# A change to a kernel

A Trainium2 kernel in raw Bass. Each change is traced through the code before it is run; then its result is given, and at the end why.

## The inputs

From the reference program:

~~~python
kernel_name = 'mk_perceiver_d1_seqx_r2_a6c956'
~~~

The reference program's inputs, by name, type and shape:

~~~text
x: float32 [8, 64, 512]
ctx_1024: float32 [8, 1601, 512]
L0_xattn_Wq: float32 [512, 512]
L0_xattn_bq: float32 [512]
L0_xattn_Wk: float32 [512, 512]
L0_xattn_bk: float32 [512]
L0_xattn_Wv: float32 [512, 512]
L0_xattn_bv: float32 [512]
L0_xattn_ln_gamma: float32 [512]
L0_xattn_ln_beta: float32 [512]
L0_attn_q_weight: float32 [512, 16, 32]
L0_attn_v_weight: float32 [512, 16, 32]
L0_attn_out_w: float32 [512, 512]
L0_attn_out_b: float32 [512]
L0_ffn_w_q: float32 [512, 512]
L0_ffn_w_k: float32 [512, 512]
L0_ffn_w_gate: float32 [512, 64]
L0_ffn_value_experts: float32 [8, 8, 512, 64]
L0_ffn_output_experts: float32 [8, 8, 64, 512]
~~~

## The kernel

This version passes the check below. Parts that the changes do not touch are left out, as marked.

~~~python
from contextlib import ExitStack
from math import sqrt
import concourse.bass as bass
from concourse import mybir
F32 = mybir.dt.float32
F32R = mybir.dt.float32r
BF16 = mybir.dt.bfloat16
ALU = mybir.AluOpType
ACT = mybir.ActivationFunctionType
AX_X = mybir.AxisListType.X
P = 128
MASKED = -1e30
LN_EPS = 1e-5
def perceiver_block(nc, a, out):
    B, S, D = a["x"].shape
# ... lines 16 to 34 left out
    with ExitStack() as ctx:
        def sb(name, shape, dt=F32):
            return ctx.enter_context(nc.sbuf_tensor(name, shape, dt))
        def sem(name):
            return ctx.enter_context(nc.semaphore(name))
# ... lines 40 to 48 left out
        kv = sb("kv", [P, B, D])
# ... lines 50 to 65 left out
        cb = sb("cb", [P, KC, P])
        scol = sb("scol", [P, KC, 4 * B])
        halves = sb("halves", [P, 48])
        hm4 = sb("hm4", [P, 4])
        which = sb("which", [P, 32])
        batch_of = sb("batch_of", [P, B])
        ones = sb("ones", [P, 1])
        blank = sb("blank", [P, D], BF16)
        expo = sb("expo", [P, NT])
        stats = sb("stats", [P, NT, 6])
        mv = sb("mv", [P, NT, 2])
        vareps = sb("vareps", [P, NT])
        rstd = sb("rstd", [P, NT])
        negmax = sb("negmax", [P, 2, H2])
        rz = sb("rz", [P, 2, H2])
        esum = sb("esum", [P, 2, H2])
        erec = sb("erec", [P, 2, H2])
        gamma, beta, out_b = par[:, 0, :], kv[:, B - 1, :], par[:, 2, :]
        cross = par
        g32f, ghf, glf = (t[:, :, :].rearrange("p k n -> p (k n)") for t in (g32, gh, gl))
        left, right, srow = raw[:, 12, :], raw[:, 11, :], raw[:, 10, :]
        row_terms = psum_tmp[:, :].rearrange("p (c j g q) -> p c j g q", c=KC, j=4, q=8)
        wv_again = raw[:, 4:8, :]
        wv_raw = sx[:, 4:8, :]
        z = sx[:, 0:4, :]
        tmp = raw[:, 9:11, :]
        wg_raw = raw[:, 8, :].rearrange("p (k n) -> p k n", n=P)
        wg_hi = hi[:, 8, :].rearrange("p (k n) -> p k n", n=P)
        wg_lo = lo[:, 8, :].rearrange("p (k n) -> p k n", n=P)
        sxf = sx[:, :, :].rearrange("p b d -> p (b d)")
        vv = sxf[:, 0:NG * H1 * (D1 + 1)].rearrange("p (g h d) -> p g h d", g=NG, h=H1)
        vals = sxf[:, 0:NT * D].rearrange("p (i h e) -> p i h e", i=NT, h=H2)
        gmT = sxf[0:H2 * NE, 3136:3136 + N]
        oT = xn
        gate_rep = [wk, g32]
        o_buf = [mb, qT]
        gm_rows = nc.dram_tensor("gm_rows", [H2 * NE, N], F32).ap()
        ering = sxf[:, 2112:2112 + 2 * D].rearrange("p (r n) -> p r n", r=2)
        gateT = sxf[:, 3136:3136 + N]
        gsc = raw[:, 11, :].rearrange("p (r n) -> p r n", r=2)
        gates = gsc[:, 0, :]
        gsel = gsc[:, 1, :]
        gm = sxf[:, 3648:3648 + NT * H2 * NE]
        tie = sb("tie", [P, NT * H2 * NE])
        gmax = sb("gmax", [P, NT * H2])
        ps = ctx.enter_context(nc.psum_tensor("ps", [P, 8, 512], F32))
        acc, mir = ps[:, 0:3, :], ps[:, 3:6, :]
        bank = [ps[:, n, :] for n in range(8)]
        ld_x, ld_qv, ld_wq, ld_wv, ld_wk, ld_par, ld_beta = (sem(s) for s in ("ld_x", "ld_qv", "ld_wq", "ld_wv", "ld_wk", "ld_par", "ld_beta"))
        ld_ctx = [sem(f"ld_ctx{c}") for c in range(CH + 1)]
        ld_first, ld_second = sem("ld_first"), sem("ld_second")
        first_hi, first_lo = sem("first_hi"), sem("first_lo")
        ld_bk, ld_bv, ld_wv2, ld_wg = (sem(s) for s in ("ld_bk", "ld_bv", "ld_wv2", "ld_wg"))
        ld_w = [sem("ld_w0"), sem("ld_w1")]
        consts, bfconst, blank_set = sem("consts"), sem("bfconst"), sem("blank_set")
        c_mm, c_done, ld_bq = sem("c_mm"), sem("c_done"), sem("ld_bq")
        s_stats, s_aggr, s_var, s_rstd, s_norm = (
            [sem(f"{s}{n}") for n in range(4)] for s in ("s_stats", "s_aggr", "s_var", "s_rstd", "s_norm"))
        xT_mm, xT_hi, xT_lo = sem("xT_mm"), sem("xT_hi"), sem("xT_lo")
        w_hi, w_lo, wq_low = sem("w_hi"), sem("w_lo"), sem("wq_low")
        q_mm, q_done = sem("q_mm"), sem("q_done")
        ctx_hi, ctx_lo, ctx_sum, sum_out = (sem(s) for s in ("ctx_hi", "ctx_lo", "ctx_sum", "sum_out"))
        gram_mm, cr_act, cr_dve, g_up, mir_mm, g_add, gt_mm, gh_done, gl_done = (
            sem(s) for s in ("gram_mm", "cr_act", "cr_dve", "g_up", "mir_mm", "g_add", "gt_mm", "gh_done", "gl_done"))
        m_mm, m_done, kv_mm, kv_done = (sem(s) for s in ("m_mm", "m_done", "kv_mm", "kv_done"))
        half_ones, s_mm, srow_done, sT_mm, s_done, r_mm, pick_done = (
            sem(s) for s in ("half_ones", "s_mm", "srow_done", "sT_mm", "s_done", "r_mm", "pick_done"))
        bk_near, rk_near, rv_sum, right_near, rb_done, r2_mm, r2_dve, r2_act = (
            sem(s) for s in ("bk_near", "rk_near", "rv_sum", "right_near", "rb_done", "r2_mm", "r2_dve", "r2_act"))
        att_mm, y_done, xb_done, z_done, x1_done, ob_done = (
            sem(s) for s in ("att_mm", "y_done", "xb_done", "z_done", "x1_done", "ob_done"))
        qq_done, vv_mm, vv_done, samepos_done = (sem(s) for s in ("qq_done", "vv_mm", "vv_done", "samepos_done"))
        d_mm, d_add, d_exp, sqb_mm, row_done, d_rec, nv_mm, nv_done, vv_ones = (
            sem(s) for s in ("d_mm", "d_add", "d_exp", "sqb_mm", "row_done", "d_rec", "nv_mm", "nv_done", "vv_ones"))
        lg_mm, mx_done, nm_done, e_done, eT_mm, eT_done = (
            sem(s) for s in ("lg_mm", "mx_done", "nm_done", "e_done", "eT_mm", "eT_done"))
        pT_mm, pT_hi, pT_lo, op_mm, x2_done = (sem(s) for s in ("pT_mm", "pT_hi", "pT_lo", "op_mm", "x2_done"))
        k_done, wg_hi_done, wg_lo_done, gl_mm, gT_done, gl2_mm, ge_done, g_step, gm_done = (
            sem(s) for s in ("k_done", "wg_hi_done", "wg_lo_done", "gl_mm", "gT_done", "gl2_mm", "ge_done", "g_step", "gm_done"))
        gmT_mm, gmT_done, gm_stored = (sem(s) for s in ("gmT_mm", "gmT_done", "gm_stored"))
        ld_rep = [sem("ld_rep0"), sem("ld_rep1")]
# ... lines 147 to 152 stand in the diff
        def blocks(w):
            return w.rearrange("(k p) n -> p k n", p=P)
        def half(h):
            return slice(4 * h, 4 * h + 4)
        def parts(e):
            return NT * (e + 1) if e < 2 else 2 * NT + e - 1
        def of_tile(i):
            return slice(i * P, (i + 1) * P)
        def by_batch(t):
            return t.rearrange("p k (b q) -> p k b q", q=S)
        def vq_bank():
            return bank[7][:, 2 * P:3 * P]
        def num_tile(i):
            pair_of_banks = ps[:, 2 * (i // 2):2 * (i // 2) + 2, 2 * P * (i % 2):2 * P * (i % 2) + 2 * P]
            return pair_of_banks.rearrange("p b (k q) -> p k b q", q=S)
        def chunk(c):
            return (slice(ROWS * c, ROWS * c + ROWS), P) if c < CH else (slice(CH * ROWS, CH * ROWS + 1), REM)
        def upper(t, bank_step):
            return t[:, 0:3 * bank_step].rearrange("p (m n) -> p m n", m=3)[:, :, 0:3 * P]
        def last_block(t):
            return t[:, 15 * P:16 * P]
        def lower(t):
            return t[:, P:16 * P].rearrange("p (m n) -> p m n", m=3)[:, :, 2 * P:4 * P]
        def xT_bank(n, k):
            return (6 + k % 2, (1, 2, 4, 5)[k], k)[n]
        def pair_base(n, h):
            return KC * (2 * n - 1) + KC * h
        def q2_bank(c):
            return bank[(7, 6, 4, 5)[c]]
        def q1_bank(c):
            return bank[(3, 0, 6, 7)[c]]
        def vv_bank(g):
            return bank[(6, 7, 3, 7)[g]]
        def norm_bank(c):
            return bank[(3, 0)[c // 2]]
        def att_bank(i):
            return bank[(5, 0, 3, 7)[i]]
        def head_block(t, c, j):
            return t[D1 * j:D1 * j + D1, D1 * c:D1 * c + D1]
        def by_head_of(t):
            return t.rearrange("p (c j d) -> p c j d", j=4, d=D1)
        def spread_heads(t):
            return t[:, 0:P].rearrange("p (c d) -> p c d", d=D1).unsqueeze(2).broadcast_to([P, KC, 4, D1])
        near_heads = headmask[:, :].rearrange("p (j d) -> p j d", d=D1).unsqueeze(1).broadcast_to([P, KC, 4, D1])
        def right_of(b):
            return raw[:, 4 + b, :] if b < B - 1 else psum_tmp[:, :]
        groups = ((0, 2), (2, 4), (4, 7))
        def group_bank(n):
            return bank[(1, 2, 4)[n]][:, 0:P * (groups[n][1] - groups[n][0])]
        def by_tile(t):
            return t.rearrange("p (c j d) -> p c j d", j=4, d=D1)
        def near4(rows):
            return hm4[rows, :].unsqueeze(1).unsqueeze(3).broadcast_to([rows.stop - rows.start, KC, 4, D1])
        def pair(n):
            return slice(2 * P * n, 2 * P * n + 2 * P)
        def near_heads_of(c):
            return kv[:, 2 * c:2 * c + 2, :].rearrange("p k n -> p (k n)")
        def near_bank(j):
            return (1, 2, 4, 5)[j]
        def num_bank(c, g):
            return ((0, 3), (6, 7), (4, 5), (1, 2))[c][g // 2]
        def num_heads(c):
            pairs = ps[:, 0:4:3, :] if c == 0 else ps[:, num_bank(c, 0):num_bank(c, 0) + 2, :]
            return pairs[:, :, 0:8 * (D1 + 1)].rearrange("p k (h d) -> p k h d", d=D1 + 1)
        def turn_bank(c):
            return bank[3 * (c % 2)]
        def natural(t):
            return t.rearrange("p (t s q) -> p s t q", t=B, q=8)
        def grouped(t):
            return t.rearrange("p (s t q) -> p s t q", t=B, q=8)
        def out_bank(i):
            return bank[(7, 6, 4, 5)[i]]
        def three(pe, dst, wh, wl, xh, xl, first, last):
            pe.matmul(dst, wh, xh, start=first, stop=False)
            pe.matmul(dst, wh, xl, start=False, stop=False)
            return pe.matmul(dst, wl, xh, start=False, stop=last)
        @block.sync
        def _(sp):
            def load_ctx(b, c):
                r, k = chunk(c)
# ... lines 233 to 371 left out
            pool.wait_ge(ld_beta, 16)
            pool.wait_ge(sum_out, B)
            for i in range(NT):
                pool.tensor_tensor(xres[:, i, :], xres[:, i, :], beta[:, :], ALU.add).then_inc(xb_done, 1)
            for i in range(3):
                rstd_of(1, i)
                rstd_of(2, i)
            def add_out_b(i):
                if i == 0:
                    pool.wait_ge(ld_par, 32)
                pool.wait_ge(s_norm[2], i + 1)
                pool.tensor_tensor(xres[:, i, :], xres[:, i, :], out_b[:, :], ALU.add).then_inc(ob_done, 1)
            for i in range(3):
                add_out_b(i)
            rstd_of(1, 3)
            rstd_of(2, 3)
            add_out_b(3)
            pool.wait_ge(kv_mm, B)
            pool.memset(wg_raw[:, :, H2 * NE:P], 0.0).then_inc(wg_hi_done, 1)
            for i in range(NT):
                rstd_of(3, i)
            pool.wait_ge(nv_mm, KC)
            pool.wait_ge(s_norm[3], NT)
            pool.memset(vals[:, :, :, :], 0.0).then_inc(v_zero, 1)
            pool.wait_ge(v_zero, 1)
            def add_values(e):
                for i in range(NT):
                    pool.wait_ge(v_gated, e * NT + i + 1)
                    v = vals[:, i, :, :]
                    pool.tensor_tensor(v, v, tmp[:, i % 2, :].rearrange("p (h k) -> p h k", k=D2), ALU.add).then_inc(v_added, 1)
            with pool.Fori(0, NE) as e:
                add_values(e)
        @block.scalar
        def _(act):
            def xT_high(n, ks=range(KC)):
                for k in ks:
                    act.wait_ge(xT_mm, KC * (n + n // 2) + k + 1)
                    act.activation(gh[:, k, :], bank[xT_bank(n, k)][:, :], ACT.Copy).then_inc(xT_hi, 1)
            def ctx_high(b, c, first):
                r, k = chunk(c)
                act.wait_ge(ld_ctx[c], b * 16 + 16)
                if not first:
                    act.wait_ge(gram_mm, b * 4 + c - 3)
                act.activation(hi[0:k, r, :], raw[0:k, r, :], ACT.Copy).then_inc(ctx_hi, 1)
            def first_high(c, t):
                if c == 0 and t < 2:
                    act.wait_ge((ld_first, ld_second)[t], 16)
                else:
                    act.wait_ge(ld_ctx[c], 16)
                r = ROWS * c + t
                act.activation(hi[:, r, :], raw[:, r, :], ACT.Copy).then_inc(first_hi if t < ROWS - 1 else ctx_hi, 1)
            def cross_rows(b):
                act.wait_ge(gram_mm, b * 4 + 4)
                act.wait_ge(mir_mm, b)
                act.wait_ge(g_add, b * 5)
                for m in range(2):
                    act.activation(cross[:, m, :], bank[3 + m][:, :], ACT.Copy).then_inc(cr_act, 1)
                if isinstance(b, int) and b == B - 1:
                    act.wait_ge(s_mm, 1)
                    act.activation(srow, bank[7][:, :], ACT.Copy).then_inc(srow_done, 1)
                act.wait_ge(gh_done, b * 3)
                act.wait_ge(gl_done, b * 3)
                act.wait_ge(gt_mm, b)
                upper_copy()
            def upper_copy():
                act.activation(upper(g32f, 5 * P), acc[:, :, 0:3 * P], ACT.Copy).then_inc(g_up, 1)
                act.activation(last_block(g32f), acc[:, 2, 3 * P:4 * P], ACT.Copy).then_inc(g_up, 1)
            def gh_high(b):
                act.wait_ge(m_mm, b * 4)
                act.wait_ge(gl_done, b * 3)
                act.wait_ge(g_add, b * 5 + 5)
                act.wait_ge(gt_mm, b + 1)
                act.activation(lower(ghf), mir[:, 0:2, :].rearrange("p m n -> p (m n)")[:, 0:6 * P].rearrange("p (m n) -> p m n", m=3),
                               ACT.Copy).then_inc(gh_done, 1)
                act.activation(upper(ghf, 5 * P), upper(g32f, 5 * P), ACT.Copy).then_inc(gh_done, 1)
                act.activation(last_block(ghf), last_block(g32f), ACT.Copy).then_inc(gh_done, 1)
            def m_copy(b, ms=range(KC)):
                for m in ms:
                    act.wait_ge(m_mm, b * 4 + m + 1)
                    act.activation(mb[:, m, :], bank[6 + m % 2][:, :], ACT.Copy).then_inc(m_done, 1)
# ... lines 452 to 457 stand in the diff
            xT_high(0, (0, 1))
            xT_high(0, (2, 3))
            act.wait_ge(gram_mm, 4)
            upper_copy()
            for m in range(2):
                act.activation(cross[:, m, :], bank[3 + m][:, :], ACT.Copy).then_inc(cr_act, 1)
            ctx_high(1, 0, False)
            act.wait_ge(gt_mm, 1)
            act.activation(lower(g32f), mir[:, 0:2, :].rearrange("p m n -> p (m n)")[:, 0:6 * P].rearrange("p (m n) -> p m n", m=3),
                           ACT.Copy).then_inc(gh_done, 1)
            ctx_high(1, 1, False)
            act.wait_ge(ld_wv, 16)
            act.wait_ge(q_mm, KC)
            act.activation(wvh[:, :, :], wv_raw, ACT.Copy).then_inc(w_hi, 1)
            act.wait_ge(gh_done, 1)
            act.wait_ge(g_add, 5)
            act.activation(gh[:, :, :], g32[:, :, :], ACT.Copy).then_inc(gh_done, 2)
            ctx_high(1, 2, False)
            ctx_high(1, 3, False)
            cross_rows(1)
            ctx_high(2, 0, False)
            m_copy(0)
            gh_high(1)
            with act.Fori(2, B - 1) as b:
                for c in range(1, 4):
                    ctx_high(b, c, False)
                cross_rows(b)
                ctx_high(b + 1, 0, False)
                m_copy(b - 1)
                gh_high(b)
            for c in range(1, 4):
                ctx_high(B - 1, c, False)
            cross_rows(B - 1)
            def w_high(n, slot, count):
                act.wait_ge(ld_w[slot], 16 * count)
                act.activation(hi[:, half(slot), :], raw[:, half(slot), :], ACT.Copy).then_inc(w_hi, 1)
            m_copy(B - 2, (0,))
            act.wait_ge(sT_mm, 1)
            act.activation(scol[:, :, :].rearrange("p k (b r) -> p k b r", r=4),
                           bank[7][:, :].rearrange("p (k b r) -> p k b r", k=KC, b=B)[:, :, :, 0:4], ACT.Copy).then_inc(s_done, 1)
            m_copy(B - 2, (1,))
            w_high(W_Q1, 0, 1)
            m_copy(B - 2, (2,))
            def right_part(b):
                act.wait_ge(right_near, 1)
                act.activation(right_of(b), right, ACT.Copy, scale=batch_of[:, b:b + 1]).then_inc(rb_done, 1)
            def last_gh_high():
                act.wait_ge(m_mm, (B - 1) * 4)
                act.wait_ge(gl_done, (B - 1) * 3)
                act.wait_ge(g_add, B * 5)
                act.activation(upper(ghf, 5 * P), upper(g32f, 5 * P), ACT.Copy).then_inc(gh_done, 1)
                act.activation(last_block(ghf), last_block(g32f), ACT.Copy).then_inc(gh_done, 1)
                act.wait_ge(gt_mm, B)
                act.activation(lower(ghf), mir[:, 0:2, :].rearrange("p m n -> p (m n)")[:, 0:6 * P].rearrange("p (m n) -> p m n", m=3),
                               ACT.Copy).then_inc(gh_done, 1)
            def group_spread(n):
                act.wait_ge(r2_mm, n + 1)
                src = group_bank(n).rearrange("p (m d) -> p m d", d=D1)
                dst = kv[:, groups[n][0]:groups[n][1], :].rearrange("p b (c j d) -> p (b c) j d", j=4, d=D1)
                for j in range(4):
                    act.activation(dst[:, :, j, :], src, ACT.Copy, scale=headmask[:, D1 * j:D1 * j + 1]).then_inc(r2_act, 1)
            for b in range(4):
                right_part(b)
            m_copy(B - 2, (3,))
            last_gh_high()
            group_spread(1)
            act.wait_ge(kv_mm, B - 1)
            act.activation(kv[:, B - 2, 0:P], bank[6][:, 0:P], ACT.Copy).then_inc(kv_done, 1)
            for b in range(4, 7):
                right_part(b)
            m_copy(B - 1, (0,))
            group_spread(2)
            right_part(B - 1)
            m_copy(B - 1, (1,))
            w_high(W_OUT, 1, 1)
            m_copy(B - 1, (2, 3))
            def xT_pair_high(n, h):
                for k in range(KC):
                    act.wait_ge(xT_mm, pair_base(n, h) + k + 1)
                    act.activation(gh[:, k, pair(h)], bank[xT_bank(n, k)][:, pair(h)], ACT.Copy).then_inc(xT_hi, 1)
            xT_pair_high(1, 0)
            xT_pair_high(1, 1)
            for k in range(KC):
                act.wait_ge(q_mm, KC + k + 1)
                act.activation(grouped(qT[:, k, :]), natural(q1_bank(k)[:, :]), ACT.Copy).then_inc(q_done, 1)
# ... lines 543 to 546 left out
            def values_out(g):
                act.wait_ge(vv_mm, g + 1)
                act.activation(vv[:, g, :, 0:D1], vv_bank(g)[:, :].rearrange("p (h d) -> p h d", d=D1), ACT.Copy,
                               scale=INV1).then_inc(vv_done, 1)
            def near_high(c):
                act.wait_ge(pT_mm, c + 1)
                act.activation(natural(wvh[:, c, :]), grouped(turn_bank(c)[:, :]), ACT.Copy).then_inc(pT_hi, 1)
# ... lines 554 to 564 left out
            act.activation(wg_hi, wg_raw, ACT.Copy).then_inc(wg_hi_done, 1)
# ... lines 566 to 580 left out
            for k in range(KC):
                act.wait_ge(q_mm, 2 * KC + k + 1)
                act.activation(qT[:, k, :], q2_bank(k)[:, :], ACT.Copy, scale=SCALE2).then_inc(q_done, 1)
            w_high(W_VE, 0, 3)
            act.wait_ge(gl_mm, 1)
            act.activation(gateT[0:H2 * NE, :], bank[0][0:H2 * NE, :], ACT.Copy).then_inc(gT_done, 1)
# ... lines 587 to 590 left out
            def expert_high(w, used):
                act.wait_ge(ld_w[w % 2], 16 * (3 + w // 2))
                act.wait_ge(used[0], used[1])
                act.activation(hi[:, half(w % 2), :], raw[:, half(w % 2), :], ACT.Copy).then_inc(w_hi, 1)
            for e in range(NE):
# ... lines 596 to 599 left out
                if e == 0:
                    act.wait_ge(gmT_mm, 1)
                    act.activation(gmT, bank[2][0:H2 * NE, :], ACT.Copy).then_inc(gmT_done, 1)
            def o_high(e, i):
                act.wait_ge(o_mul, NT * e + i + 1)
                act.activation((wvh, gh)[e][:, :, of_tile(i)], o_buf[e][:, :, of_tile(i)], ACT.Copy).then_inc(o_hi, 1)
# ... lines 606 to 612 left out
            for e in range(2, NE):
                expert_high(NE + e, (out_mm, e - 1))
                act.wait_ge(o_mul, parts(e))
                act.activation((wvh, gh)[e % 2][:, :, :], o_buf[e % 2][:, :, :], ACT.Copy).then_inc(o_hi, 1)
        @block.tensor
        def _(pe):
# ... lines 619 to 785 left out
            def run_in():
                pe.wait_ge(blank_set, 1)
# ... lines 788 to 828 left out
            def group_corrections(n):
# ... lines 830 to 836 left out
                pe.matmul(group_bank(n), ident[:, :], kv[:, first:end, 0:P], start=True, stop=False, skip_group_check=True)
# ... lines 838 to 845 left out
            def attend(i):
# ... lines 847 to 858 left out
                for c in range(KC):
                    for b in (2 * i, 2 * i + 1):
                        cols = slice(c * P, (c + 1) * P)
                        p0 = S * (b % 2)
                        mm = pe.matmul(att_bank(i)[p0:p0 + S, cols], qT[:, c, b * S:(b + 1) * S], kv[:, b, cols],
# ... lines 864 to 948 left out
            def head_values(g):
# ... lines 950 to 955 left out
                for c in range(KC):
                    pe.wait_ge(q_done, KC + c + 1)
                    mm = pe.matmul(vv_bank(g)[:, c * P:(c + 1) * P], qT[:, c, g * P:(g + 1) * P], cb[:, c, :], start=True, stop=True)
# ... lines 959 to 1107 left out
            def weigh(i):
# ... lines 1109 to 1111 left out
                for n in range(4):
                    for b in range(2):
                        row = slice(b * S, b * S + S)
                        col = 2 * P * (i % 2) + n * S
                        for hh in range(2):
                            queries_of = slice(n * P + (i % 2) * S, n * P + (i % 2) * S + S)
                            mm = pe.matmul(bank[2 * (i // 2) + b][hh * D2:(hh + 1) * D2, col:col + S], vals[row, i, 2 * n + hh, :],
                                           kv[row, 2 * (i // 2) + hh, queries_of], start=True, stop=True, skip_group_check=True)
# ... lines 1120 to 1149 left out
                    for k in range(KC):
                        rows = slice(i * P, (i + 1) * P)
                        mm = three(pe, bank[4 + i][:, :], bh[:, k, rows], bl[:, k, rows], hi[:, 4 * (e % 2) + k, :],
                                   lo[:, 4 * (e % 2) + k, :], e == 0 and k == 0, e == NE - 1 and k == KC - 1)
                    if e == NE - 1:
                        mm.then_inc(out_mm, 1)
                if e < NE - 1:
                    mm.then_inc(out_mm, 1)
            for e in range(NE):
                output_products(e)
        @block.vector
        def _(dve):
            def norm_front(n, i):
                src = xn if n == 1 else xres
                dve.bn_stats(stats[:, i, :], src[:, i, :]).then_inc(s_stats[n], 1)
                dve.wait_ge(s_stats[n], i + 1)
                dve.bn_aggr(mv[:, i, :], stats[:, i, :]).then_inc(s_aggr[n], 1)
                dve.wait_ge(s_aggr[n], i + 1)
                dve.tensor_scalar(vareps[:, i:i + 1], mv[:, i, 1:2], LN_EPS, None, ALU.add).then_inc(s_var[n], 1)
            def norm_back(n, i):
                src = xn if n == 1 else xres
                dve.wait_ge(s_rstd[n], i + 1)
                dve.tensor_scalar(xn[:, i, :], src[:, i, :], mv[:, i, 0:1], rstd[:, i:i + 1],
                                  ALU.subtract, ALU.mult).then_inc(s_norm[n], 1)
            def xT_low(n, ks=range(KC)):
                for k in ks:
                    dve.wait_ge(xT_hi, KC * (n + n // 2) + k + 1)
                    dve.tensor_tensor(gl[:, k, :], bank[xT_bank(n, k)][:, :], gh[:, k, :].bitcast(F32), ALU.subtract).then_inc(xT_lo, 1)
            def query_copy(k):
                dve.wait_ge(q_mm, k + 1)
                dve.tensor_scalar(qT[:, k, :], bank[6 + k % 2][:, :], bq[:, k:k + 1], INV1, ALU.add, ALU.mult).then_inc(q_done, 1)
            def ctx_low(b, c):
                r, k = chunk(c)
                dve.wait_ge(ctx_hi, b * 4 + c + 1)
                dve.tensor_tensor(lo[0:k, r, :], raw[0:k, r, :], hi[0:k, r, :].bitcast(F32), ALU.subtract).then_inc(ctx_lo, 1)
            def cross_copy(b, first):
                dve.wait_ge(gram_mm, b * 4 + 4)
                if not first:
                    dve.wait_ge(mir_mm, b)
                dve.tensor_copy(cross[:, 2, :], mir[:, 2, :]).then_inc(cr_dve, 1)
            def g_sums(b, first):
                dve.wait_ge(g_up, b * 2 + 2)
                dve.wait_ge(cr_act, b * 2 + 2)
                dve.wait_ge(cr_dve, b + 1)
                g = g32f[:, 0:10 * P].rearrange("p (m n) -> p m n", m=2)[:, :, 0:P]
                dve.tensor_tensor(g, g, cross[:, 2, :].rearrange("p (m n) -> p m n", n=P)[:, 0:4:3, :], ALU.add).then_inc(g_add, 1)
                g = g32[:, 2, 2 * P:4 * P]
                dve.tensor_tensor(g, g, cross[:, 0, 2 * P:4 * P], ALU.add).then_inc(g_add, 1)
                g = g32[:, 3, :].rearrange("p (m n) -> p m n", n=P)[:, 0:4:3, :]
                dve.tensor_tensor(g, g, cross[:, 1, :].rearrange("p (m n) -> p m n", n=P)[:, 0:4:3, :], ALU.add).then_inc(g_add, 1)
                dve.wait_ge(g_add, b * 5 + 3)
                dve.wait_ge(mir_mm, b + 1)
                g = upper(g32f, 5 * P)
                dve.tensor_tensor(g, g, mir[:, :, 0:3 * P], ALU.add).then_inc(g_add, 1)
                g = last_block(g32f)
                dve.tensor_tensor(g, g, mir[:, 2, 3 * P:4 * P], ALU.add).then_inc(g_add, 1)
            def gl_lower(b):
                dve.wait_ge(gh_done, b * 3 + 1)
                dve.tensor_tensor(lower(glf), mir[:, 0:2, :].rearrange("p m n -> p (m n)")[:, 0:6 * P].rearrange("p (m n) -> p m n", m=3),
                                  lower(ghf).bitcast(F32), ALU.subtract).then_inc(gl_done, 1)
            def gl_upper(b):
                dve.wait_ge(g_add, b * 5 + 5)
                dve.wait_ge(gh_done, b * 3 + 3)
                dve.tensor_tensor(upper(glf, 5 * P), upper(g32f, 5 * P), upper(ghf, 5 * P).bitcast(F32), ALU.subtract).then_inc(gl_done, 1)
                dve.tensor_tensor(last_block(glf), last_block(g32f), last_block(ghf).bitcast(F32), ALU.subtract).then_inc(gl_done, 1)
            def kv_keep(b):
                dve.wait_ge(kv_mm, b + 1)
                dve.tensor_copy(kv[:, b, 0:P], bank[6][:, 0:P]).then_inc(kv_done, 1)
            def kv_spread(b):
                dve.wait_ge(kv_mm, b + 1)
                dve.tensor_tensor(by_head_of(kv[:, b, :]), spread_heads(bank[6]), near_heads, ALU.mult).then_inc(kv_done, 1)
            def sum_copy(b):
                dve.wait_ge(ctx_sum, b * NADD + NADD)
                dve.tensor_scalar(sx[:, b, :], psum_tmp[:, :], 1.0, None, ALU.mult).then_inc(sum_out, 1)
            def first_low(c, t):
                if t < ROWS - 1:
                    dve.wait_ge(first_hi, (ROWS - 1) * c + t + 1)
                else:
                    dve.wait_ge(ctx_hi, c + 1)
                r = ROWS * c + t
# ... lines 1230 to 1235 stand in the diff
            dve.wait_ge(ld_x, 16)
            for i in range(NT):
                norm_front(0, i)
            first_low(2, 0)
            first_low(2, 1)
            for i in range(NT):
                norm_back(0, i)
            first_low(2, 2)
            first_low(2, 3)
            ctx_low(0, 3)
            xT_low(0, (0, 1))
            def wq_part(ks, done):
                dve.tensor_tensor(wvl[:, ks, :], mb[:, ks, :], wvh[:, ks, :].bitcast(F32), ALU.subtract).then_inc(done, 1)
            dve.wait_ge(w_hi, 1)
            wq_part(slice(0, 3), wq_low)
            xT_low(0, (2, 3))
            wq_part(slice(3, 4), w_lo)
            cross_copy(0, True)
            dve.wait_ge(ld_bq, 16)
            query_copy(0)
            g_sums(0, True)
            query_copy(1)
            ctx_low(1, 0)
            query_copy(2)
            ctx_low(1, 1)
            query_copy(3)
            sum_copy(0)
            dve.wait_ge(w_hi, 2)
            dve.tensor_tensor(wvl[:, :, :], wv_raw, wvh[:, :, :].bitcast(F32), ALU.subtract).then_inc(w_lo, 1)
            ctx_low(1, 2)
            ctx_low(1, 3)
            dve.wait_ge(gh_done, 3)
            dve.tensor_tensor(gl[:, :, :], g32[:, :, :], gh[:, :, :].bitcast(F32), ALU.subtract).then_inc(gl_done, 3)
            dve.tensor_reduce(samepos[:, :], ident[:, :].rearrange("p (m q) -> p q m", q=8), AX_X, ALU.add).then_inc(samepos_done, 1)
            dve.wait_ge(samepos_done, 1)
            dve.tensor_scalar(apart[:, :], samepos[:, :], 1.0, -MASKED, ALU.subtract, ALU.mult).then_inc(samepos_done, 1)
            dve.tensor_reduce(hm4[:, :], ident[:, :].rearrange("p (n j) -> p j n", j=4), AX_X, ALU.add).then_inc(pick_done, 1)
            dve.tensor_reduce(which[:, :], ident[:, :].rearrange("p (n j) -> p n j", j=4), AX_X, ALU.add).then_inc(pick_done, 1)
            dve.wait_ge(pick_done, 2)
            dve.tensor_reduce(batch_of[:, :], which[:, :].rearrange("p (r b) -> p b r", b=B), AX_X, ALU.add).then_inc(pick_done, 1)
            cross_copy(1, False)
            g_sums(1, False)
            ctx_low(2, 0)
            sum_copy(1)
            gl_lower(1)
            kv_keep(0)
            with dve.Fori(2, B - 1) as b:
                ctx_low(b, 1)
                gl_upper(b - 1)
                for c in range(2, 4):
                    ctx_low(b, c)
                cross_copy(b, False)
                ctx_low(b + 1, 0)
                sum_copy(b)
                g_sums(b, False)
                gl_lower(b)
                kv_keep(b - 1)
            ctx_low(B - 1, 1)
            gl_upper(B - 2)
            for c in range(2, 4):
                ctx_low(B - 1, c)
            def w_low(n, slot):
                dve.wait_ge(w_hi, n + 3)
                dve.tensor_tensor(lo[:, half(slot), :], raw[:, half(slot), :], hi[:, half(slot), :].bitcast(F32),
                                  ALU.subtract).then_inc(w_lo, 1)
            sum_copy(B - 1)
            cross_copy(B - 1, False)
            g_sums(B - 1, False)
            dve.wait_ge(ld_bk, 16)
            top, low = slice(0, 64), slice(64, P)
            dve.tensor_tensor(by_tile(left[top, :]), by_tile(left[top, :]), near4(top), ALU.mult).then_inc(bk_near, 1)
            dve.wait_ge(r_mm, 1)
            dve.wait_ge(ld_bv, 16)
            dve.scalar_tensor_tensor(out=right[top, :], in0=right[top, :], scalar=0.5 * T, in1=bank[0][top, :],
                                     op0=ALU.mult, op1=ALU.add).then_inc(rv_sum, 1)
            dve.tensor_tensor(by_tile(left[low, :]), by_tile(bank[0][low, :]), near4(low), ALU.mult).then_inc(rk_near, 1)
            dve.wait_ge(rv_sum, 1)
            dve.wait_ge(pick_done, 3)
            dve.tensor_tensor(by_tile(right), by_tile(right), near4(slice(0, P)), ALU.mult).then_inc(right_near, 1)
            w_low(W_Q1, 0)
            def group_spread(n):
                dve.wait_ge(r2_mm, n + 1)
                for b in range(groups[n][0], groups[n][1]):
                    m = b - groups[n][0]
                    dve.tensor_tensor(by_head_of(kv[:, b, :]), spread_heads(group_bank(n)[:, m * P:(m + 1) * P]), near_heads,
# ... lines 1321 to 1372 left out
            dve.tensor_tensor(by_head_of(cb[:, :, :].rearrange("p k n -> p (k n)")), spread_heads(vq_bank()), near_heads,
# ... lines 1374 to 1497 left out
            for e in range(NE):
# ... lines 1499 to 1501 left out
                for i in range(NT if e < NE - 1 else 3):
# ... lines 1503 to 1505 left out
                    if e < NT and i == 2:
                        unit_eT(e, kv[:, e, :])
# ... lines 1508 to 1556 left out
def kernel(x, ctx_1024, L0_xattn_Wq, L0_xattn_bq, L0_xattn_Wk, L0_xattn_bk, L0_xattn_Wv, L0_xattn_bv,
# ... lines 1558 to 1562 left out
    D = x.shape[-1]
# ... lines 1564 to 1585 left out
~~~

## The check

Each version is built for the chip and then run in the instruction-level simulator with its race detector on. The run must end, and the outputs must be finite and agree with the reference within bounds. A version can fail by a data race, a semaphore race, a deadlock, NaN or inf, wrong values, a read of memory that it has not written, or a refusal by the build. The simulator fills memory that was never written with NaN and refuses most reads of bytes that still belong to an earlier tile. The race detector takes semaphore waits and drains, with what follows from them, as order. Queue order serves between TensorE's matmuls and transposes, except in the row-tile case below; on another engine it does not order a compute instruction's write after an earlier compute instruction's read, whatever the distance. It also counts as data races, when nothing orders them, two engines on one PSUM bank and 32-partition quadrant, reads included; two matmuls from different row tiles of one tiling mode into one bank and quadrant; and two Pool instructions in which different Q7 cores both read or both write the same 16 partitions, the cores being counted from each operand's start partition. A wait on an engine's compute instruction covers its earlier compute instructions. Most reads of SBUF or PSUM bytes last written under another tensor's name are refused, padding included.

## Change 1, to the kernel above

~~~diff
--- before.py
+++ after.py
@@ -147,6 +147,8 @@
         v_zero, v_mm, v_gated, v_added = (sem(s) for s in ("v_zero", "v_mm", "v_gated", "v_added"))
         e_rec, e_scaled, num_mm, oT_done = (sem(s) for s in ("e_rec", "e_scaled", "num_mm", "oT_done"))
         o_mul, o_hi, o_lo, out_mm, fin, st_out = (sem(s) for s in ("o_mul", "o_hi", "o_lo", "out_mm", "fin", "st_out"))
+        sem_zz = sem("zz")
+        tq = kv[:, 3, 0:256]
         block = ctx.enter_context(nc.Block())
         W_Q1, W_OUT, W_Q2, W_K2, W_VE, W_OE = 0, 1, 2, 3, 4, 4 + NE
         w_fixed = [a["qw"], a["owT"], a["wq2"], a["wk2"]]
@@ -452,6 +454,8 @@
             for c in range(3):
                 for t in range(ROWS):
                     first_high(c, t)
+            act.wait_ge(sem_zz, 4)
+            act.activation(cb[32:64, 1, :], cb[0:32, 0, :], ACT.Copy).then_inc(sem_zz, 1)
             ctx_high(0, 3, True)
             act.wait_ge(ld_wq, 16)
             act.activation(wvh[:, :, :], mb[:, :, :], ACT.Copy).then_inc(w_hi, 1)
@@ -1230,6 +1234,15 @@
                 dve.tensor_tensor(lo[:, r, :], raw[:, r, :], hi[:, r, :].bitcast(F32), ALU.subtract
                                   ).then_inc(first_lo if t < ROWS - 1 else ctx_lo, 1)
             dve.memset(blank[:, :], 0.0).then_inc(blank_set, 1)
+            zz = sem_zz
+            dve.memset(tq[:, :], 0.0).then_inc(zz, 1)
+            dve.wait_ge(zz, 1)
+            dve.transpose(cb[:, 0:2, :].rearrange("p k n -> p (k n)"), tq[:, 0:256]).then_inc(zz, 1)
+            dve.wait_ge(zz, 2)
+            dve.transpose(cb[32:64, 0, 0:32], tq[0:32, 0:32]).then_inc(zz, 1)
+            dve.wait_ge(zz, 3)
+            dve.transpose(cb[:, 0:2, :].rearrange("p k n -> p (k n)"), bank[6][:, 0:256]).then_inc(zz, 1)
+            dve.wait_ge(zz, 4)
             for c in range(2):
                 for t in range(ROWS):
                     first_low(c, t)
~~~

### Trace

1. The diff, in order.
   - Hunk 1 adds semaphore `sem_zz` and the view `tq = kv[:, 3, 0:256]`, [128, 256] fp32 in SBUF.
   - Hunk 2, on ScalarE between the `first_high` calls and `ctx_high(0, 3, True)`, waits for `sem_zz` 4, copies `cb[0:32, 0, :]` to `cb[32:64, 1, :]` and increments `sem_zz`.
   - Hunk 3, on VectorE after the memset of `blank`, zeroes `tq`, then does three transposes into `cb`: from `tq[:, 0:256]`, from `tq[0:32, 0:32]`, and from `bank[6][:, 0:256]`. Each increments `sem_zz` and is followed by a wait.

2. Semaphore values. The memset makes 1, the transposes make 2, 3 and 4, and ScalarE makes 5. VectorE waits for 1, 2, 3 and 4 directly after the matching increment. Could the ScalarE increment meet one of those waits? ScalarE adds only after `act.wait_ge(sem_zz, 4)`, and 4 needs all four VectorE increments. No wait can be met by a different increment.

3. Deadlock. ScalarE reaches its new wait after `first_high(c, t)` for c = 0..2, which need only loads (`ld_first`, `ld_second`, `ld_ctx[c]`). VectorE reaches its fourth increment with waits on its own semaphore alone. VectorE later waits for `first_hi` and `ctx_hi`, which ScalarE has issued before its new wait. There is no cycle among the printed lines.

4. `tq` as an operand. `dve.memset(tq[:, :], 0.0)` writes 256 columns on 128 partitions, and the first transpose reads exactly these under the name `kv`, after `wait_ge(zz, 1)`. The second transpose reads partitions 0..31, columns 0..31, inside the same bytes. Does anything else touch `kv[:, 3, :]` so early? The printed early use of `kv` is `beta = kv[:, B - 1, :]`, another row for the values of B that the groups up to 7 and the last row imply. The VectorE keeps `kv_keep(b - 1)` and the spreads come much later on the same queue, behind the waits. Early loads are in left-out lines, and nothing printed puts one at row 3.

5. Transpose shapes. VectorE transposes in 32×32 blocks. The call on [128, 256] has both dimensions divisible by 32, input and output both [128, 256]; `cb[:, 0:2, :]` flattened gives 2 * 128 = 256 columns. The second call is 32×32 on both sides, input on partitions 0..31 and output on 32..63. It has one input, so the hazard of two SBUF inputs in different quadrants does not arise. All are fp32. The fourth operation reads PSUM, which VectorE may do, with one PSUM input; 256 fp32 are 1024 bytes, within the 2 KiB bank.

6. Ordering on `cb`. The first transpose writes columns 0..255 on all partitions. The second overwrites a 32×32 block after `wait_ge(zz, 2)`, the third overwrites everything after `wait_ge(zz, 3)`. ScalarE reads `cb[0:32, 0, :]` after 4 and writes `cb[32:64, 1, :]` after the same 4, so both follow the last VectorE write. Input and output differ in partitions, 0..31 against 32..63, with 128 columns each; no overlap.

7. Later accesses of `cb`. VectorE rewrites it near the end of the attention set-up with `by_head_of(cb[:, :, :]...)`. Is the ScalarE write ordered before that? ScalarE issues `w_hi` after the copy, and VectorE waits for `w_hi` 1; a wait on an engine's compute instruction covers its earlier compute instructions. That whole-tensor write replaces all four blocks, and the TensorE reads in `head_values` follow it. So the probe values in `cb` do not appear to reach an output.

8. The read of `bank[6][:, 0:256]`. Who writes these bytes before it? The first printed users of bank 6 are the x transposes, since `xT_bank(0, k)` is 6 + k % 2. They transpose `xn`, which `norm_back(0, i)` writes on VectorE, below the new block in program order. The query products read by `query_copy(0)` are later, and the M products and value products on bank 6 come later still. None of them can have run when VectorE is in its new block.

9. Could an earlier TensorE write have filled it? `run_in` starts with `pe.wait_ge(blank_set, 1)`, and its body is left out, so its bank is unknown. `blank_set` is raised by the memset immediately before the new block, so any run-in product starts after that. The new VectorE block waits for no semaphore of TensorE, only `zz`. If `run_in` used bank 6, its write and the VectorE read would have no order between them, and TensorE writing while VectorE reads one bank and quadrant is a collision. If it used another bank, the bytes of bank 6 have never been written.

10. Can ordinary x transposes race with the read? They wait on normalised rows made after `wait_ge(zz, 4)`, so that write is ordered after the read. The printed Gram accumulation uses `acc` and `mir`, banks 0..5. No printed TensorE write collides with bank 6 at this time; the printed lines therefore show an unwritten read and not a race.

11. Does an overwrite of `cb` later excuse the read? The check refuses most reads of memory that was never written, at the read itself. The result being discarded does not help. The memset of `tq` fills only SBUF and does nothing for PSUM.

12. Weighing. The semaphore chain, shapes and `cb` ordering close. The PSUM source of the last transpose has no printed writer before it and no wait that could bring one. On the printed lines it is met on every schedule, early in the run. A data race would need the unseen run-in to aim at bank 6, which makes it the second possibility. The forecast is a refused read of unwritten PSUM.

Verdict before the run: it reads memory that it has not written, or goes out of bounds (chance of passing: 4 in 100).

### Result

The version read memory that it had not written, or went out of bounds.

~~~text
RuntimeError: Attempt to read data for psum tensor ps (id: 1) accessed memory that's uninitialized
~~~

## Trying a fix

Steps 8, 9 and 11 found it: the message's tensor `ps` (id: 1) is the source `bank[6][:, 0:256]` of the third transpose, unwritten then. The repair supplies those 256 columns, before `blank_set` lets `run_in` start, because its bank is not printed.

~~~diff
--- before.py
+++ after.py
@@ -1234,5 +1234,5 @@
                 dve.tensor_tensor(lo[:, r, :], raw[:, r, :], hi[:, r, :].bitcast(F32), ALU.subtract
                                   ).then_inc(first_lo if t < ROWS - 1 else ctx_lo, 1)
-            dve.memset(blank[:, :], 0.0).then_inc(blank_set, 1)
+            dve.memset(bank[6][:, 0:256], 0.0)
             zz = sem_zz
             dve.memset(tq[:, :], 0.0).then_inc(zz, 1)
@@ -1244,4 +1244,5 @@
             dve.transpose(cb[:, 0:2, :].rearrange("p k n -> p (k n)"), bank[6][:, 0:256]).then_inc(zz, 1)
             dve.wait_ge(zz, 4)
+            dve.memset(blank[:, :], 0.0).then_inc(blank_set, 1)
             for c in range(2):
                 for t in range(ROWS):
~~~

The new memset writes all 128 partitions and 256 columns that the transpose reads. The wait for `zz` 1 covers it as an earlier VectorE instruction, so the counts 1 to 5 stay. With `blank_set` raised after `zz` 4, run-in products follow both accesses of bank 6. The remaining risk is an early access of bank 6, `cb` or `kv` row 3 in left-out lines, which looks small. Chance of passing: 87 in 100.

The patched version passed the check.

The run confirms that the 256 columns were the fault and that, with `blank_set` raised after the probe block, nothing else in the change fails the check; the patched version was not run on a chip. The patch cures the fault and keeps the whole change. It delays `blank_set`, and with it `run_in`, behind the probe block. That move guards against an unprinted bank, and no run tested it alone. Zeroing the columns between `dve.wait_ge(zz, 2)` and the second transpose is another place, since the wait for `zz` 3 would cover it; directly before the third transpose the memset would need a wait of its own.

## Why change 1 failed

The deciding rule is the check's own: most reads of memory that the version has not written are refused, VectorE's transpose here included, whatever becomes of the result. Before the change, VectorE's first printed read of bank 6 was in `xT_low(0, (0, 1))`, behind `xT_hi`, which ScalarE raises only after `xT_mm`. The transpose from `bank[6]` waited on `zz` only, so nothing of that kind protected it.

On a chip the read would return whatever PSUM holds: the Trainium skill's PSUM page says data persists between kernels and reads 0.0 in a fresh process. The bits land in `cb`, which VectorE later overwrites whole from `vq_bank()` before `head_values` is meant to use it. So likely only the checker objects; not run, and the lines between are left out.

The trace in hindsight. The forecast was right, and step 8 decided it by finding no printed writer of bank 6 before the read.

Step 3 is false in one clause: "`first_hi` and `ctx_hi`, which ScalarE has issued before its new wait". The three rounds of `first_high` raise `ctx_hi` to 3; `ctx_low(0, 3)` needs 4, which comes from `ctx_high(0, 3, True)` after the new wait. There is still no cycle, since VectorE reaches `zz` 4 first.

Step 4 is loose where it puts the spreads on the same queue: the printed call that spreads row 3 of `kv` is ScalarE's `group_spread(1)`, for `groups[1] = (2, 4)`. It comes after `act.wait_ge(sem_zz, 4)` in that queue, so the conclusion stands.

Steps 7, 8, 9 and 10 rested partly on left-out TensorE lines. The refusal shows that bank 6 was not filled at the read. The patched version settles the semaphore, shape and deadlock doubts for the simulator. It does not settle the race doubt of step 9, because it also raises `blank_set` after the probe block and so orders `run_in` behind it. If `run_in` writes bank 6, the unpatched version could also meet a collision there on a chip.

To carry over. When an added instruction reads SBUF or PSUM, find the write of those exact bytes and the order that puts it first; a memset of another buffer beside it does not count, nor does a later overwrite of the result.
